# A change to a kernel

A Trainium2 kernel in Tile for eight cores. Each change is traced through the code before it is run; then its result is given, and at the end why.

## The inputs

From the reference program:

~~~python
kernel_name = 'mk_xattn_ffn_d1_seqx_r8_371e19'
~~~

The reference program's inputs, by name, type and shape, before any split over the cores:

~~~text
x: bfloat16 [32, 64, 128]
ctx_1024: bfloat16 [32, 64, 128]
L0_xattn_Wq: bfloat16 [128, 128]
L0_xattn_bq: bfloat16 [128]
L0_xattn_Wk: bfloat16 [128, 128]
L0_xattn_bk: bfloat16 [128]
L0_xattn_Wv: bfloat16 [128, 128]
L0_xattn_bv: bfloat16 [128]
L0_ffn_gate_w: bfloat16 [128, 8]
L0_ffn_gate_b: bfloat16 [8]
L0_ffn_w1: bfloat16 [8, 128, 1024]
L0_ffn_b1: bfloat16 [8, 1024]
L0_ffn_w2: bfloat16 [8, 512, 128]
L0_ffn_b2: bfloat16 [8, 128]
~~~

## The kernel

This version passes the check below.

~~~python
import numpy as np
import ml_dtypes
import concourse.bass as bass
from concourse import mybir
F32 = mybir.dt.float32
BF = mybir.dt.bfloat16
FR = mybir.dt.float32r
ALU = mybir.AluOpType
ACTF = mybir.ActivationFunctionType
S = 64
D = 128
E = 8
def input_shard_spec():
    return {
        "x": (("core_a", "core_b", "hbm"), None, None),
        "ctx_1024": (("core_a", "core_b", "hbm"), None, None),
    }
def _consts():
    s = np.arange(S)
    lam = s / S
    alpha = float(np.clip(1.0 * (1.0 + 0.5 * (1.5 - 2.0) / 2.0), 0.1, 3.0))
    beta = 2 * 1 + 1 - 2 * 1.5
    wave = 1.0 + 0.1 * np.sin(alpha * lam) * np.cos(-2.0 * lam + beta * lam**2)
    sg = lambda z: 1.0 / (1.0 + np.exp(-z))
    gate = lambda z: 0.9 * 0.5 + 0.1 * sg(z)
    msc = 0.4 * gate(0.7) + 0.3 * gate(0.8) + 0.3 * gate(0.6)
    kidx = s.astype(np.float32) + np.float32(1e-10)
    filt = np.exp(1j * 1.5 * np.arctan(np.log(kidx.astype(np.float64))))
    f3 = filt**3
    f3 = (f3 + np.conj(f3[(-s) % S])) / 2
    th = 2 * np.pi * np.outer(s, s) / S
    tr, ti = np.cos(th), -np.sin(th)
    g = f3[:, None] * np.exp(1j * th) / S
    def blk(a):
        z = np.zeros((2 * S, 2 * S))
        z[:S, :S] = a
        z[S:, S:] = a
        return z
    t = np.concatenate([blk(tr), blk(ti)], 1)
    t_hi = t.astype(ml_dtypes.bfloat16)
    t_lo = (t - t_hi.astype(np.float64)).astype(ml_dtypes.bfloat16)
    gm = np.stack([blk(g.real), blk(g.imag), -blk(g.imag)], 1)
    eye = np.eye(32)
    z = np.zeros((32, 32))
    W, X, Y, Z = [np.concatenate([eye if i == j else z for j in range(4)], 0) for i in range(4)]
    a_re, a_im = (W, -X), (X, W)
    b_re, b_im = (Y, Z), (-Z, Y)
    ap_re, ap_im = (W, X), (-X, W)
    nb_re, nb_im = (-Y, Z), (-Z, -Y)
    left = [a_re, a_im, b_re, b_im, nb_re, nb_im, ap_re, ap_im]
    sl = np.concatenate([np.concatenate([c[0] for c in left], 1), np.concatenate([c[1] for c in left], 1)], 1)
    amat = np.eye(128)
    amat[127, :] = -1.0
    amat[127, 127] = 0.0
    sel8 = np.zeros((8, 8, 128))
    for e in range(8):
        sel8[e, e] = 1.0
    wv = np.tile(wave, 2)[:, None]
    bf = lambda a: np.ascontiguousarray(a).astype(ml_dtypes.bfloat16)
    return dict(
        ca=np.concatenate([t_hi, t_lo], 1),
        cb=np.concatenate([bf(sl), bf(amat)], 1),
        cf=np.concatenate([gm.reshape(128, 384), np.eye(128), wv], 1).astype(np.float32),
        sel8=bf(sel8), msc=float(msc),
    )
def kernel(tc, ins, outs):
    nc = tc.nc
    C = _consts()
    msc = C["msc"]
    NU = 6
    x_d, c_d, out_d = ins["x"], ins["ctx_1024"], outs[0]
    with tc.sbuf_pool(name="sb", bufs=1) as sb, tc.tile_pool(name="wk", bufs=3) as wk, \
            tc.psum_pool(name="ps", bufs=1) as ps:
        def bank(shape, name, dt=F32):
            return ps.tile(shape, dt, name=name, tag="bank", bufs=4)
        def wbank(shape, name, dt=F32):
            return ps.tile(shape, dt, name=name, tag="wp", bufs=3)
        def const(name, shape, dt, eng):
            h = nc.inline_tensor(np.ascontiguousarray(C[name]), name="cst_" + name)
            t = sb.tile(shape, dt, name=name)
            eng.dma_start(out=t[:], in_=h.ap() if hasattr(h, "ap") else h[:])
            return t
        xs = sb.tile([128, 2, D], BF, name="xs")
        cs = sb.tile([128, 2, D], BF, name="cs")
        nc.sync.dma_start(out=xs[:], in_=x_d[:, :, :].rearrange("(t b) s d -> (b s) t d", t=2))
        nc.scalar.dma_start(out=cs[:], in_=c_d[:, :, :].rearrange("(t b) s d -> (b s) t d", t=2))
        warm = sb.tile([128, 512], BF, name="warm")
        tiny = sb.tile([128, 1], F32, name="tiny")
        ca = const("ca", [128, 512], BF, nc.sync)
        wqkv = sb.tile([128, 3, D], BF, name="wqkv")
        bqkv = sb.tile([128, 3], BF, name="bqkv")
        nc.sync.dma_start(out=wqkv[:, 0, :], in_=ins["L0_xattn_Wk"][:, :])
        cb = const("cb", [128, 640], BF, nc.sync)
        nc.sync.dma_start(out=wqkv[:, 1, :], in_=ins["L0_xattn_Wv"][:, :])
        nc.sync.dma_start(out=wqkv[:, 2, :], in_=ins["L0_xattn_Wq"][:, :])
        cf = const("cf", [128, 513], F32, nc.sync)
        t2 = [ca[:, 0:256], ca[:, 256:512]]
        selm, amat = cb[:, 0:512], cb[:, 512:640]
        gm = sb.tile([128, 384], FR, name="gm")
        gmr, gmi, gmn = gm[:, 0:128], gm[:, 128:256], gm[:, 256:384]
        eyef, wave = cf[:, 384:512], cf[:, 512:513]
        w1 = sb.tile([128, E, 1024], BF, name="w1")
        w1p = sb.tile([128, E, 1024], BF, name="w1p")
        w2 = sb.tile([128, E, 4, D], BF, name="w2")
        gwb = sb.tile([128, E], BF, name="gwb")
        gbb = sb.tile([1, E], BF, name="gbb")
        b2b = sb.tile([E, D], BF, name="b2b")
        def load_w1(e, n):
            nc.sync.dma_start(out=w1[:, e:e + n, :], in_=ins["L0_ffn_w1"][e:e + n, :, :].rearrange("e d f -> d e f"))
        def load_w2(e, n):
            nc.sync.dma_start(out=w2[:, e:e + n, :, :], in_=ins["L0_ffn_w2"][e:e + n, :, :].rearrange("e (p c) d -> p e c d", c=4))
        load_w1(0, 1)
        nc.sync.dma_start(out=gwb[:], in_=ins["L0_ffn_gate_w"][:, :])
        nc.sync.dma_start(out=gbb[:], in_=ins["L0_ffn_gate_b"][:].rearrange("(o e) -> o e", o=1))
        load_w1(1, 1)
        nc.sync.dma_start(out=w1p[127:128, :, :], in_=ins["L0_ffn_b1"][:, :].rearrange("(o e) f -> o e f", o=1))
        for e in (2, 4, 6):
            load_w1(e, 2)
        sel8 = const("sel8", [8, 8, 128], BF, nc.sync)
        nc.sync.dma_start(out=b2b[:], in_=ins["L0_ffn_b2"][:, :])
        load_w2(0, 4)
        load_w2(4, 4)
        half = sb.tile([128, 2], F32, name="half")
        mhalf = sb.tile([128, 2], F32, name="mhalf")
        last = sb.tile([1, 128], BF, name="last")
        bl = sb.tile([128, 3, 128], BF, name="bl")
        ytb = sb.tile([128, 2, 128], BF, name="ytb")
        ytf = sb.tile([128, 2, 128], F32, name="ytf")
        st1 = sb.tile([128, 2, 6], F32, name="st1")
        mv1 = sb.tile([128, 2, 2], F32, name="mv1")
        nrm = sb.tile([128, 2], F32, name="nrm")
        r1 = sb.tile([128, 2], F32, name="r1")
        sv = sb.tile([128, 2], F32, name="sv")
        aw = sb.tile([128, 2], F32, name="aw")
        xq = sb.tile([128, 2, D], FR, name="xq")
        t32 = sb.tile([128, 256], FR, name="t32")
        uc = sb.tile([128, 2, 256], FR, name="uc")
        ux = sb.tile([128, 2, 256], FR, name="ux")
        wkv = sb.tile([128, 2, 384], FR, name="wkv")
        wq = sb.tile([128, 2, 256], FR, name="wq")
        x2 = sb.tile([128, 2, D], F32, name="x2")
        st2 = sb.tile([128, 2, 6], F32, name="st2")
        mv2 = sb.tile([128, 2, 2], F32, name="mv2")
        r2 = sb.tile([128, 2], F32, name="r2")
        y = sb.tile([128, 2, D], F32, name="y")
        gwf = sb.tile([128, E], F32, name="gwf")
        mx = sb.tile([128, 2, 8], F32, name="mx")
        dl = sb.tile([128, 2], F32, name="dl")
        thd = sb.tile([128, 2], F32, name="thd")
        hs = sb.tile([128, 2, E], F32, name="hs")
        e1 = sb.tile([128, 2, E], F32, name="e1")
        G = sb.tile([128, 2, E], F32, name="G")
        gtb = sb.tile([8, 2, 128], BF, name="gtb")
        gB = sb.tile([128, 2, E, 128], BF, name="gB")
        yG = sb.tile([128, 2, E, 128], BF, name="yG")
        acc = sb.tile([128, D], F32, name="acc")
        lg = sb.tile([128, 2, E], F32, name="lg")
        ga = sb.tile([128, 2, E], F32, name="ga")
        gb = sb.tile([128, 2, E], F32, name="gb")
        kv1 = sb.tile([128, 384], F32, name="kv1")
        vs0 = sb.tile([128, 128], F32, name="vs0")
        mine = [sb.tile([128, D], BF, name="mine%d" % t) for t in range(2)]
        every = [sb.tile([128, 8, D], BF, name="every%d" % t) for t in range(2)]
        ov = out_d[:, :, :].rearrange("(r t b) s d -> (b s) t r d", r=8, t=2)
        pbig = ps.tile([128, 512], F32, name="pbig")
        pos = pbig[:, 0:256].rearrange("p (t d) -> p t d", t=2)
        V, A, P, T = nc.vector, nc.scalar, nc.gpsimd, nc.tensor
        def heat(n, cols=512):
            for _ in range(n):
                T.matmul(pbig[:, 0:cols], warm[:, 0:128], warm[:, 0:cols], start=True, stop=True)
        def stats(src, t, st, mv):
            V.bn_stats(out=st[:, t, :], in_=src[:, t, :])
            V.bn_aggr(out=mv[:, t, :], in_=st[:, t, :])
        folds = {}
        def fold(e, j):
            p = wbank([128, 512], "pfw")
            T.matmul(p[:], amat, w1[:, e, 512 * j:512 * j + 512], start=True, stop=True)
            folds[e, j] = p
        def fev(e, j):
            p = folds[e, j]
            A.copy(out=w1p[0:127, e, 512 * j:512 * j + 512], in_=p[0:127, :])
        tm = {}
        def prod(left, right, nm, ri, eng=None):
            if ri == 0:
                tm[nm] = (wk.tile([128, 2, 2, 128], F32, name="pr" + nm, tag="pr"),
                          wk.tile([128, 2, 2, 2, 32], F32, name="sm" + nm, tag="sm"),
                          wk.tile([128, 2, 2, 32], FR if nm[0] == "d" else F32, name="res" + nm, tag="res" + nm[0]))
            (eng or V).tensor_tensor(
                out=tm[nm][0][:, ri].rearrange("p a (j c) -> p a j c", c=32),
                in0=left.rearrange("p (a j c) -> p a j c", a=2, c=32),
                in1=right.rearrange("p (a r c) -> p a r c", a=2, r=2)[:, :, ri, :].unsqueeze(2).broadcast_to([128, 2, 4, 32]),
                op=ALU.mult)
        def psum2(nm, eng):
            pr, sm, _ = tm[nm]
            eng.tensor_tensor(out=sm[:].rearrange("p r q i c -> p r (q i c)"), in0=pr[:, :, 0, :], in1=pr[:, :, 1, :], op=ALU.add)
        def comb(nm, eng):
            _, sm, res = tm[nm]
            eng.tensor_tensor(out=res[:, :, 0, :], in0=sm[:, 0, :, 0, :], in1=sm[:, 1, :, 1, :], op=ALU.subtract)
            eng.tensor_tensor(out=res[:, :, 1, :], in0=sm[:, 0, :, 1, :], in1=sm[:, 1, :, 0, :], op=ALU.add)
        def flat(nm):
            return tm[nm][2][:].rearrange("p a r c -> p (a r c)")
        def inverse(t):
            pa = bank([128, 128], "patt%d" % t)
            o4 = pa[:].rearrange("p (a i c) -> p a i c", a=2, i=2)
            dq = tm["d%d" % t][2]
            T.matmul(pa[:], gmr, flat("d%d" % t), start=True, stop=False, skip_group_check=True)
            T.matmul(o4[:, :, 0, :], gmn, dq[:, :, 1, :], start=False, stop=False, skip_group_check=True)
            T.matmul(o4[:, :, 1, :], gmi, dq[:, :, 0, :], start=False, stop=True, skip_group_check=True)
            return pa
        def residual(t, pa):
            V.tensor_tensor(out=x2[:, t, 0:96], in0=pa[:, 0:96], in1=xs[:, t, 0:96], op=ALU.add)
            V.tensor_tensor(out=x2[:, t, 96:128], in0=xs[:, t, 96:128], in1=pa[:, 96:128], op=ALU.subtract)
        def rstd2(t):
            V.tensor_scalar(out=r2[:, t:t + 1], in0=mv2[:, t, 1:2], scalar1=1e-5, scalar2=None, op0=ALU.add)
            P.tensor_tensor(out=r2[:, t:t + 1], in0=r2[:, t:t + 1], in1=mhalf[:, 0:1], op=ALU.pow)
        def norm2(t, eng):
            eng.tensor_scalar(out=y[:, t, :], in0=x2[:, t, :], scalar1=mv2[:, t, 0:1], scalar2=r2[:, t:t + 1],
                              op0=ALU.subtract, op1=ALU.mult)
        def transpose(t):
            pyts[t] = bank([128, 128], "pyt0") if t == 0 else wbank([128, 128], "pyt1")
            T.transpose(pyts[t][:], y[:, t, :], eyef)
            A.copy(out=ytb[0:127, t, :], in_=pyts[t][0:127, :])
        pyts = {}
        plg = {}
        def ycopy(t):
            if t == 0:
                V.tensor_copy(out=ytf[0:127, t, :], in_=pyts[t][0:127, :])
            else:
                A.copy(out=ytf[0:127, t, :], in_=pyts[t][0:127, :])
        def logits(t):
            plg[t] = wbank([128, E], "plg")
            T.matmul(plg[t][:], ytf[:, t, :], gwf[:], start=True, stop=True)
        def lcopy(t):
            A.copy(out=lg[:, t, :], in_=plg[t][:])
        def top2(t):
            V.max(out=mx[:, t, :], in_=plg[t][:])
        def choose(t):
            P.tensor_tensor(out=dl[:, t:t + 1], in0=mx[:, t, 0:1], in1=mx[:, t, 1:2], op=ALU.subtract)
            P.tensor_scalar(out=hs[:, t, :], in0=lg[:, t, :], scalar1=mx[:, t, 1:2], scalar2=0.5, op0=ALU.is_ge, op1=ALU.mult)
            P.tensor_scalar(out=ga[:, t, :], in0=lg[:, t, :], scalar1=mx[:, t, 0:1], scalar2=1.0, op0=ALU.is_equal, op1=ALU.mult)
            P.tensor_tensor(out=e1[:, t, :], in0=ga[:, t, :], in1=hs[:, t, :], op=ALU.subtract)
        def weight(t):
            A.activation(out=thd[:, t:t + 1], in_=dl[:, t:t + 1], func=ACTF.Tanh, scale=0.5)
            P.tensor_scalar(out=gb[:, t, :], in0=e1[:, t, :], scalar1=thd[:, t:t + 1], scalar2=1.0, op0=ALU.mult, op1=ALU.mult)
            P.tensor_tensor(out=G[:, t, :], in0=gb[:, t, :], in1=hs[:, t, :], op=ALU.add)
        def gate_t(t):
            pgt = wbank([8, 128], "pgt")
            T.transpose(pgt[:], G[:, t, :], eyef)
            A.copy(out=gtb[:, t, :], in_=pgt[:])
        def b2term(t):
            T.matmul(pos[:, t, :], gtb[:, t, :], b2b[:], start=t == 0, stop=False, skip_group_check=True)
        def spread(t, e0, n):
            p = wbank([128, 4, 128], "pgb")
            for i in range(n):
                T.matmul(p[:, i, :], sel8[:, e0 + i, :], gtb[:, t, :], start=True, stop=True)
            A.copy(out=gB[:, t, e0:e0 + n, :], in_=p[:, 0:n, :])
            for i in range(n):
                P.tensor_tensor(out=yG[:, t, e0 + i, :], in0=ytb[:, t, :], in1=gB[:, t, e0 + i, :], op=ALU.mult)
        acts = {}
        def upg(t, e):
            act = wk.tile([128, 4, 128], BF, name="act", tag="act", bufs=7)
            wv = w1p[:, e, :].rearrange("d (h p c) -> d h p c", h=2, c=4)
            pg = bank([128, 4, 128], "pg")
            for c in range(4):
                T.matmul(pg[:, c, :], wv[:, 1, :, c], ytb[:, t, :], start=True, stop=True)
            sg = wk.tile([128, 4, 128], BF, name="sg", tag="sg", bufs=4)
            A.activation(out=sg[:], in_=pg[:], func=ACTF.Silu)
            acts[t, e] = [act, None, sg]
        def upx(t, e):
            scaled = t == 1 or e >= NU
            wv = w1p[:, e, :].rearrange("d (h p c) -> d h p c", h=2, c=4)
            px = bank([128, 4, 128], "px")
            for c in range(4):
                T.matmul(px[:, c, :], wv[:, 0, :, c], yG[:, t, e, :] if scaled else ytb[:, t, :], start=True, stop=True)
            acts[t, e][1] = px
        def mult(t, e):
            act, px, sg = acts[t, e]
            V.tensor_tensor(out=act[:], in0=px[:], in1=sg[:], op=ALU.mult)
        def down(t, e):
            act = acts[t, e][0]
            if t == 0 and e < NU:
                po = wbank([128, 128], "po")[:]
                for c in range(4):
                    T.matmul(po, act[:, c, :], w2[:, e, c, :], start=c == 0, stop=c == 3)
                pos_of[e] = po
            else:
                for c in range(4):
                    T.matmul(pos[:, t, :], act[:, c, :], w2[:, e, c, :], start=False, stop=e == E - 1 and c == 3,
                             skip_group_check=True)
        pos_of = {}
        def accumulate(e):
            src = x2[:, 0, :] if e == 0 else acc[:]
            V.scalar_tensor_tensor(out=acc[:], in0=pos_of[e], scalar=G[:, 0, e:e + 1], in1=src, op0=ALU.mult, op1=ALU.add)
        def send(t):
            V.tensor_tensor(out=mine[t][:], in0=pos[:, t, :], in1=acc[:] if t == 0 else x2[:, 1, :], op=ALU.add)
            with tc.collective(replica_groups=[list(range(8))], shared_outs=[every[t][:]], sems=1) as cc:
                (recv,) = cc.sems
                cc.remote_dma_broadcast_einops(every[t][:], mine[t][:], remote_sem=recv, repeat="R p f -> S p R f")
                cc.wait_inc(recv, 16, acquire=[every[t][:]])
            nc.sync.dma_start(out=ov[:, t], in_=every[t][:])
        ET = mybir.EngineType
        with tc.manual_schedule(engines={ET.PE, ET.Activation, ET.DVE, ET.Pool}):
            V.memset(warm[:], 0.0)
            A.activation(out=tiny[:], in_=warm[:, 0:1], func=ACTF.Silu)
            V.memset(half[:], 0.5)
            V.memset(mhalf[:], -0.5)
            V.memset(last[:], 0.0)
            V.memset(last[:, 127:128], 1.0)
            V.memset(bl[:], 0.0)
            V.memset(ytb[96:128], 1.0)
            V.memset(ytf[96:128], 1.0)
            heat(6)
            for i, n in enumerate(("k", "v", "q")):
                P.dma_start(out=bqkv[:, i:i + 1], in_=ins["L0_xattn_b" + n][:].rearrange("(p o) -> p o", o=1))
            for t in range(2):
                V.bn_stats(out=st1[:, t, :], in_=xs[:, t, :])
            for t in range(2):
                V.bn_aggr(out=mv1[:, t, :], in_=st1[:, t, :])
            V.tensor_scalar(out=r1[:], in0=mv1[:, :, 1], scalar1=1e-5, scalar2=None, op0=ALU.add)
            V.reciprocal(out=nrm[:], in_=r1[:])
            V.scalar_tensor_tensor(out=nrm[:], in0=mv1[:, :, 1], scalar=128.0, in1=nrm[:], op0=ALU.mult, op1=ALU.mult)
            P.tensor_tensor(out=nrm[:], in0=nrm[:], in1=half[:], op=ALU.pow)
            P.tensor_tensor(out=r1[:], in0=r1[:], in1=mhalf[:], op=ALU.pow)
            P.tensor_tensor(out=t32[:], in0=t2[0], in1=t2[1], op=ALU.add)
            for b in range(2):
                P.tensor_scalar(out=bl[:, :, 64 * b:64 * b + 1], in0=bqkv[:].rearrange("p (i o) -> p i o", o=1),
                                scalar1=64.0, scalar2=0.0, op0=ALU.mult, op1=ALU.add)
            pu = []
            for t in range(2):
                p = wbank([128, 256], "puc%d" % t)
                T.matmul(p[:], cs[:, t, :], t2[0], start=True, stop=False)
                T.matmul(p[:], cs[:, t, :], t2[1], start=False, stop=True)
                pu.append(p)
            A.mul(out=uc[:, 0], in_=pu[0][:], mul=msc)
            V.tensor_scalar(out=uc[:, 1], in0=pu[1][:], scalar1=msc, scalar2=None, op0=ALU.mult)
            pwk = bank([128, 2, 256], "pwk")
            T.matmul(pwk[:].rearrange("p r c -> p (r c)"), wqkv[:, 0, :], selm, start=True, stop=True)
            pwv = bank([128, 2, 128], "pwv")
            T.matmul(pwv[:], wqkv[:, 1, :], selm.rearrange("p (r c) -> p r c", r=2)[:, :, 0:128], start=True, stop=True)
            pwq = bank([128, 512], "pwq")
            T.matmul(pwq[:], wqkv[:, 2, :], selm, start=True, stop=True)
            A.activation(out=sv[:], in_=nrm[:], func=ACTF.Tanh, scale=0.5)
            A.copy(out=wkv[:, :, 0:256], in_=pwk[:])
            A.copy(out=wkv[:, :, 256:384], in_=pwv[:])
            A.copy(out=wq[:].rearrange("p r c -> p (r c)"), in_=pwq[:])
            heat(3, 256)
            V.tensor_scalar(out=sv[:], in0=sv[:], scalar1=-1.95, scalar2=-1.95, op0=ALU.mult, op1=ALU.add)
            for _ in range(10):
                V.scalar_tensor_tensor(out=sv[:], in0=sv[:], scalar=3.9, in1=sv[:], op0=ALU.add, op1=ALU.mult)
            V.tensor_scalar(out=aw[:], in0=sv[:], scalar1=-0.1 / 3.9, scalar2=0.95, op0=ALU.mult, op1=ALU.add)
            V.scalar_tensor_tensor(out=aw[:], in0=aw[:], scalar=wave, in1=r1[:], op0=ALU.mult, op1=ALU.mult)
            for t in range(2):
                V.tensor_scalar(out=xq[:, t, :], in0=xs[:, t, :], scalar1=mv1[:, t, 0:1], scalar2=aw[:, t:t + 1],
                                op0=ALU.subtract, op1=ALU.mult)
            P.tensor_copy(out=gm[:], in_=cf[:, 0:384])
            P.tensor_copy(out=gm[:], in_=cf[:, 0:384])
            def both(e, j):
                fold(e, j)
                fev(e, j)
            pkv = []
            for t in range(2):
                p = bank([128, 384], "pkv%d" % t)
                T.matmul(p[:], uc[:, t, 0:128], wkv[:, 0, :], start=True, stop=False, skip_group_check=True)
                T.matmul(p[:, 0:256], bl[:, 0, :], selm[:, 0:256], start=False, stop=False, skip_group_check=True)
                T.matmul(p[:, 256:384], bl[:, 1, :], selm[:, 0:128], start=False, stop=False, skip_group_check=True)
                T.matmul(p[:], uc[:, t, 128:256], wkv[:, 1, :], start=False, stop=True, skip_group_check=True)
                pkv.append(p)
                if t == 0:
                    A.copy(out=vs0[:], in_=p[:, 256:384])
                    both(0, 0)
                else:
                    A.copy(out=kv1[:], in_=p[:])
            both(0, 1)
            fold(1, 0)
            fold(1, 1)
            prod(pkv[0][:, 0:256], vs0[:], "m0", 0)
            prod(pkv[0][:, 0:256], vs0[:], "m0", 1)
            psum2("m0", V)
            comb("m0", V)
            for ri in range(2):
                prod(kv1[:, 0:256], kv1[:, 256:384], "m1", ri, P)
            psum2("m1", P)
            comb("m1", P)
            for t in range(2):
                pux = bank([128, 256], "pux%d" % t)
                T.matmul(pux[:], xq[:, t, :], t32[:], start=True, stop=True)
                A.copy(out=ux[:, t, :], in_=pux[:])
            fev(1, 0)
            fev(1, 1)
            pq = [None, None]
            def query(t):
                pq[t] = bank([128, 256], "pq%d" % t)
                T.matmul(pq[t][:], bl[:, 2, :], selm[:, 0:256], start=True, stop=False)
                for ri in range(2):
                    T.matmul(pq[t][:], ux[:, t, 128 * ri:128 * ri + 128], wq[:, ri, :], start=False, stop=ri == 1)
            query(0)
            both(2, 0)
            query(1)
            for e, j in ((2, 1), (3, 0), (3, 1), (4, 0)):
                both(e, j)
            prod(pq[0][:], flat("m0"), "d0", 0)
            prod(pq[0][:], flat("m0"), "d0", 1)
            psum2("d0", V)
            comb("d0", V)
            pa0 = inverse(0)
            both(4, 1)
            both(5, 0)
            heat(1)
            both(5, 1)
            prod(pq[1][:], flat("m1"), "d1", 0)
            prod(pq[1][:], flat("m1"), "d1", 1)
            residual(0, pa0)
            V.bn_stats(out=st2[:, 0, :], in_=x2[:, 0, :])
            V.bn_aggr(out=mv2[:, 0, :], in_=st2[:, 0, :])
            rstd2(0)
            psum2("d1", V)
            comb("d1", V)
            pgw = wbank([128, E], "pgw")
            T.matmul(pgw[:], amat, gwb[:], start=True, stop=False)
            T.matmul(pgw[:], last[:], gbb[:], start=False, stop=True)
            A.copy(out=gwf[:], in_=pgw[:])
            both(6, 0)
            heat(1)
            norm2(0, V)
            pa1 = inverse(1)
            transpose(0)
            residual(1, pa1)
            V.bn_stats(out=st2[:, 1, :], in_=x2[:, 1, :])
            ycopy(0)
            V.bn_aggr(out=mv2[:, 1, :], in_=st2[:, 1, :])
            heat(1)
            upg(0, 0)
            upx(0, 0)
            rstd2(1)
            logits(0)
            lcopy(0)
            upg(0, 1)
            mult(0, 0)
            top2(0)
            choose(0)
            upx(0, 1)
            both(6, 1)
            norm2(1, V)
            weight(0)
            upg(0, 2)
            mult(0, 1)
            transpose(1)
            ycopy(1)
            upx(0, 2)
            both(7, 0)
            mult(0, 2)
            upg(0, 3)
            logits(1)
            lcopy(1)
            gate_t(0)
            top2(1)
            choose(1)
            upx(0, 3)
            both(7, 1)
            mult(0, 3)
            upg(0, 4)
            down(0, 0)
            weight(1)
            upx(0, 4)
            spread(0, 6, 2)
            b2term(0)
            accumulate(0)
            mult(0, 4)
            upg(0, 5)
            down(0, 1)
            gate_t(1)
            upx(0, 5)
            accumulate(1)
            mult(0, 5)
            spread(1, 0, 4)
            upg(0, 6)
            down(0, 2)
            accumulate(2)
            units = [(t, e) for t in range(2) for e in range(8)]
            nd = 3
            for i in range(6, 16):
                upx(*units[i])
                mult(*units[i])
                if i + 1 < 16:
                    upg(*units[i + 1])
                for _ in range(2 if i in (8, 10) else 1):
                    d = units[nd]
                    down(*d)
                    if d < (0, NU):
                        accumulate(d[1])
                    nd += 1
                    if d == (0, 7):
                        send(0)
                if i == 7:
                    spread(1, 4, 4)
                    b2term(1)
            while nd < 16:
                down(*units[nd])
                nd += 1
            send(1)
~~~

## The check

Each version is built for the chip and then run in the instruction-level simulator with its race detector on. The run must end, and the outputs must be finite and agree with the reference within bounds. A version can fail by a data race, a semaphore race, a deadlock, NaN or inf, wrong values, a read of memory that it has not written, or a refusal by the build. The simulator fills memory that was never written with NaN and refuses most reads of bytes that still belong to an earlier tile. Tile gives a tile its slot at its first write; tiles of one tag take their slots in the order in which the code first writes them, while other ready work may be reordered; a deadlock over slots is found when the kernel is built.

## Change 1, to the kernel above

~~~diff
--- before.py
+++ after.py
@@ -52,22 +52,19 @@
     amat = np.eye(128)
     amat[127, :] = -1.0
     amat[127, 127] = 0.0
-    sel8 = np.zeros((8, 8, 128))
-    for e in range(8):
-        sel8[e, e] = 1.0
     wv = np.tile(wave, 2)[:, None]
     bf = lambda a: np.ascontiguousarray(a).astype(ml_dtypes.bfloat16)
     return dict(
         ca=np.concatenate([t_hi, t_lo], 1),
         cb=np.concatenate([bf(sl), bf(amat)], 1),
-        cf=np.concatenate([gm.reshape(128, 384), np.eye(128), wv], 1).astype(np.float32),
-        sel8=bf(sel8), msc=float(msc),
+        cf=np.concatenate([gm.reshape(128, 384), np.eye(128)], 1).astype(np.float32),
+        wv=wv.astype(np.float32),
+        msc=float(msc),
     )
 def kernel(tc, ins, outs):
     nc = tc.nc
     C = _consts()
     msc = C["msc"]
-    NU = 6
     x_d, c_d, out_d = ins["x"], ins["ctx_1024"], outs[0]
     with tc.sbuf_pool(name="sb", bufs=1) as sb, tc.tile_pool(name="wk", bufs=3) as wk, \
             tc.psum_pool(name="ps", bufs=1) as ps:
@@ -93,12 +90,11 @@
         cb = const("cb", [128, 640], BF, nc.sync)
         nc.sync.dma_start(out=wqkv[:, 1, :], in_=ins["L0_xattn_Wv"][:, :])
         nc.sync.dma_start(out=wqkv[:, 2, :], in_=ins["L0_xattn_Wq"][:, :])
-        cf = const("cf", [128, 513], F32, nc.sync)
+        wave = const("wv", [128, 1], F32, nc.sync)
         t2 = [ca[:, 0:256], ca[:, 256:512]]
         selm, amat = cb[:, 0:512], cb[:, 512:640]
         gm = sb.tile([128, 384], FR, name="gm")
         gmr, gmi, gmn = gm[:, 0:128], gm[:, 128:256], gm[:, 256:384]
-        eyef, wave = cf[:, 384:512], cf[:, 512:513]
         w1 = sb.tile([128, E, 1024], BF, name="w1")
         w1p = sb.tile([128, E, 1024], BF, name="w1p")
         w2 = sb.tile([128, E, 4, D], BF, name="w2")
@@ -113,10 +109,11 @@
         nc.sync.dma_start(out=gwb[:], in_=ins["L0_ffn_gate_w"][:, :])
         nc.sync.dma_start(out=gbb[:], in_=ins["L0_ffn_gate_b"][:].rearrange("(o e) -> o e", o=1))
         load_w1(1, 1)
+        cf = const("cf", [128, 512], F32, nc.sync)
+        eyef = cf[:, 384:512]
         nc.sync.dma_start(out=w1p[127:128, :, :], in_=ins["L0_ffn_b1"][:, :].rearrange("(o e) f -> o e f", o=1))
         for e in (2, 4, 6):
             load_w1(e, 2)
-        sel8 = const("sel8", [8, 8, 128], BF, nc.sync)
         nc.sync.dma_start(out=b2b[:], in_=ins["L0_ffn_b2"][:, :])
         load_w2(0, 4)
         load_w2(4, 4)
@@ -151,14 +148,11 @@
         e1 = sb.tile([128, 2, E], F32, name="e1")
         G = sb.tile([128, 2, E], F32, name="G")
         gtb = sb.tile([8, 2, 128], BF, name="gtb")
-        gB = sb.tile([128, 2, E, 128], BF, name="gB")
-        yG = sb.tile([128, 2, E, 128], BF, name="yG")
-        acc = sb.tile([128, D], F32, name="acc")
+        acc = sb.tile([128, 2, D], F32, name="acc")
         lg = sb.tile([128, 2, E], F32, name="lg")
         ga = sb.tile([128, 2, E], F32, name="ga")
         gb = sb.tile([128, 2, E], F32, name="gb")
-        kv1 = sb.tile([128, 384], F32, name="kv1")
-        vs0 = sb.tile([128, 128], F32, name="vs0")
+        kv = [sb.tile([128, 384], F32, name="kv%d" % t) for t in range(2)]
         mine = [sb.tile([128, D], BF, name="mine%d" % t) for t in range(2)]
         every = [sb.tile([128, 8, D], BF, name="every%d" % t) for t in range(2)]
         ov = out_d[:, :, :].rearrange("(r t b) s d -> (b s) t r d", r=8, t=2)
@@ -176,9 +170,9 @@
             p = wbank([128, 512], "pfw")
             T.matmul(p[:], amat, w1[:, e, 512 * j:512 * j + 512], start=True, stop=True)
             folds[e, j] = p
-        def fev(e, j):
+        def fev(e, j, copy=None):
             p = folds[e, j]
-            A.copy(out=w1p[0:127, e, 512 * j:512 * j + 512], in_=p[0:127, :])
+            (copy or A.copy)(out=w1p[0:127, e, 512 * j:512 * j + 512], in_=p[0:127, :])
         tm = {}
         def prod(left, right, nm, ri, eng=None):
             if ri == 0:
@@ -203,9 +197,9 @@
             pa = bank([128, 128], "patt%d" % t)
             o4 = pa[:].rearrange("p (a i c) -> p a i c", a=2, i=2)
             dq = tm["d%d" % t][2]
-            T.matmul(pa[:], gmr, flat("d%d" % t), start=True, stop=False, skip_group_check=True)
-            T.matmul(o4[:, :, 0, :], gmn, dq[:, :, 1, :], start=False, stop=False, skip_group_check=True)
-            T.matmul(o4[:, :, 1, :], gmi, dq[:, :, 0, :], start=False, stop=True, skip_group_check=True)
+            T.matmul(o4[:, :, 1, :], gmi, dq[:, :, 0, :], start=True, stop=False, skip_group_check=True)
+            T.matmul(pa[:], gmr, flat("d%d" % t), start=False, stop=False, skip_group_check=True)
+            T.matmul(o4[:, :, 0, :], gmn, dq[:, :, 1, :], start=False, stop=True, skip_group_check=True)
             return pa
         def residual(t, pa):
             V.tensor_tensor(out=x2[:, t, 0:96], in0=pa[:, 0:96], in1=xs[:, t, 0:96], op=ALU.add)
@@ -248,14 +242,9 @@
             T.transpose(pgt[:], G[:, t, :], eyef)
             A.copy(out=gtb[:, t, :], in_=pgt[:])
         def b2term(t):
-            T.matmul(pos[:, t, :], gtb[:, t, :], b2b[:], start=t == 0, stop=False, skip_group_check=True)
-        def spread(t, e0, n):
-            p = wbank([128, 4, 128], "pgb")
-            for i in range(n):
-                T.matmul(p[:, i, :], sel8[:, e0 + i, :], gtb[:, t, :], start=True, stop=True)
-            A.copy(out=gB[:, t, e0:e0 + n, :], in_=p[:, 0:n, :])
-            for i in range(n):
-                P.tensor_tensor(out=yG[:, t, e0 + i, :], in0=ytb[:, t, :], in1=gB[:, t, e0 + i, :], op=ALU.mult)
+            T.matmul(pos[:, t, :], gtb[:, t, :], b2b[:], start=True, stop=True)
+        def base(t):
+            V.tensor_tensor(out=acc[:, t, :], in0=acc[:, t, :], in1=pos[:, t, :], op=ALU.add)
         acts = {}
         def upg(t, e):
             act = wk.tile([128, 4, 128], BF, name="act", tag="act", bufs=7)
@@ -267,32 +256,31 @@
             A.activation(out=sg[:], in_=pg[:], func=ACTF.Silu)
             acts[t, e] = [act, None, sg]
         def upx(t, e):
-            scaled = t == 1 or e >= NU
             wv = w1p[:, e, :].rearrange("d (h p c) -> d h p c", h=2, c=4)
             px = bank([128, 4, 128], "px")
             for c in range(4):
-                T.matmul(px[:, c, :], wv[:, 0, :, c], yG[:, t, e, :] if scaled else ytb[:, t, :], start=True, stop=True)
+                T.matmul(px[:, c, :], wv[:, 0, :, c], ytb[:, t, :], start=True, stop=True)
             acts[t, e][1] = px
         def mult(t, e):
             act, px, sg = acts[t, e]
             V.tensor_tensor(out=act[:], in0=px[:], in1=sg[:], op=ALU.mult)
         def down(t, e):
             act = acts[t, e][0]
-            if t == 0 and e < NU:
-                po = wbank([128, 128], "po")[:]
-                for c in range(4):
-                    T.matmul(po, act[:, c, :], w2[:, e, c, :], start=c == 0, stop=c == 3)
-                pos_of[e] = po
-            else:
-                for c in range(4):
-                    T.matmul(pos[:, t, :], act[:, c, :], w2[:, e, c, :], start=False, stop=e == E - 1 and c == 3,
-                             skip_group_check=True)
+            po = wbank([128, 128], "po")[:]
+            for c in range(4):
+                T.matmul(po, act[:, c, :], w2[:, e, c, :], start=c == 0, stop=c == 3)
+            pos_of[t, e] = po
         pos_of = {}
-        def accumulate(e):
-            src = x2[:, 0, :] if e == 0 else acc[:]
-            V.scalar_tensor_tensor(out=acc[:], in0=pos_of[e], scalar=G[:, 0, e:e + 1], in1=src, op0=ALU.mult, op1=ALU.add)
+        def prev(t, e):
+            return x2[:, t, :] if e == 0 else acc[:, t, :]
+        def gather(t, e):
+            sc = wk.tile([128, 128], F32, name="sc", tag="sc", bufs=4)
+            A.activation(out=sc[:], in_=pos_of[t, e], func=ACTF.Identity, scale=G[:, t, e:e + 1])
+            P.tensor_tensor(out=acc[:, t, :], in0=prev(t, e), in1=sc[:], op=ALU.add)
+        def accumulate(t, e):
+            V.scalar_tensor_tensor(out=mine[t][:] if e == E - 1 else acc[:, t, :], in0=pos_of[t, e],
+                                   scalar=G[:, t, e:e + 1], in1=prev(t, e), op0=ALU.mult, op1=ALU.add)
         def send(t):
-            V.tensor_tensor(out=mine[t][:], in0=pos[:, t, :], in1=acc[:] if t == 0 else x2[:, 1, :], op=ALU.add)
             with tc.collective(replica_groups=[list(range(8))], shared_outs=[every[t][:]], sems=1) as cc:
                 (recv,) = cc.sems
                 cc.remote_dma_broadcast_einops(every[t][:], mine[t][:], remote_sem=recv, repeat="R p f -> S p R f")
@@ -309,7 +297,7 @@
             V.memset(bl[:], 0.0)
             V.memset(ytb[96:128], 1.0)
             V.memset(ytf[96:128], 1.0)
-            heat(6)
+            heat(4)
             for i, n in enumerate(("k", "v", "q")):
                 P.dma_start(out=bqkv[:, i:i + 1], in_=ins["L0_xattn_b" + n][:].rearrange("(p o) -> p o", o=1))
             for t in range(2):
@@ -317,14 +305,13 @@
             for t in range(2):
                 V.bn_aggr(out=mv1[:, t, :], in_=st1[:, t, :])
             V.tensor_scalar(out=r1[:], in0=mv1[:, :, 1], scalar1=1e-5, scalar2=None, op0=ALU.add)
-            V.reciprocal(out=nrm[:], in_=r1[:])
-            V.scalar_tensor_tensor(out=nrm[:], in0=mv1[:, :, 1], scalar=128.0, in1=nrm[:], op0=ALU.mult, op1=ALU.mult)
+            P.tensor_tensor(out=nrm[:], in0=mv1[:, :, 1], in1=r1[:], op=ALU.divide)
             P.tensor_tensor(out=nrm[:], in0=nrm[:], in1=half[:], op=ALU.pow)
-            P.tensor_tensor(out=r1[:], in0=r1[:], in1=mhalf[:], op=ALU.pow)
-            P.tensor_tensor(out=t32[:], in0=t2[0], in1=t2[1], op=ALU.add)
             for b in range(2):
                 P.tensor_scalar(out=bl[:, :, 64 * b:64 * b + 1], in0=bqkv[:].rearrange("p (i o) -> p i o", o=1),
                                 scalar1=64.0, scalar2=0.0, op0=ALU.mult, op1=ALU.add)
+            P.tensor_tensor(out=r1[:], in0=r1[:], in1=mhalf[:], op=ALU.pow)
+            P.tensor_tensor(out=t32[:], in0=t2[0], in1=t2[1], op=ALU.add)
             pu = []
             for t in range(2):
                 p = wbank([128, 256], "puc%d" % t)
@@ -339,48 +326,41 @@
             T.matmul(pwv[:], wqkv[:, 1, :], selm.rearrange("p (r c) -> p r c", r=2)[:, :, 0:128], start=True, stop=True)
             pwq = bank([128, 512], "pwq")
             T.matmul(pwq[:], wqkv[:, 2, :], selm, start=True, stop=True)
-            A.activation(out=sv[:], in_=nrm[:], func=ACTF.Tanh, scale=0.5)
+            A.activation(out=sv[:], in_=nrm[:], func=ACTF.Tanh, scale=0.5 * float(np.sqrt(128.0)))
             A.copy(out=wkv[:, :, 0:256], in_=pwk[:])
             A.copy(out=wkv[:, :, 256:384], in_=pwv[:])
             A.copy(out=wq[:].rearrange("p r c -> p (r c)"), in_=pwq[:])
-            heat(3, 256)
+            heat(2, 256)
             V.tensor_scalar(out=sv[:], in0=sv[:], scalar1=-1.95, scalar2=-1.95, op0=ALU.mult, op1=ALU.add)
             for _ in range(10):
                 V.scalar_tensor_tensor(out=sv[:], in0=sv[:], scalar=3.9, in1=sv[:], op0=ALU.add, op1=ALU.mult)
             V.tensor_scalar(out=aw[:], in0=sv[:], scalar1=-0.1 / 3.9, scalar2=0.95, op0=ALU.mult, op1=ALU.add)
-            V.scalar_tensor_tensor(out=aw[:], in0=aw[:], scalar=wave, in1=r1[:], op0=ALU.mult, op1=ALU.mult)
+            V.scalar_tensor_tensor(out=aw[:], in0=aw[:], scalar=wave[:], in1=r1[:], op0=ALU.mult, op1=ALU.mult)
             for t in range(2):
                 V.tensor_scalar(out=xq[:, t, :], in0=xs[:, t, :], scalar1=mv1[:, t, 0:1], scalar2=aw[:, t:t + 1],
                                 op0=ALU.subtract, op1=ALU.mult)
-            P.tensor_copy(out=gm[:], in_=cf[:, 0:384])
-            P.tensor_copy(out=gm[:], in_=cf[:, 0:384])
-            def both(e, j):
+            def both(e, j, copy=None):
                 fold(e, j)
-                fev(e, j)
-            pkv = []
+                fev(e, j, copy)
             for t in range(2):
                 p = bank([128, 384], "pkv%d" % t)
-                T.matmul(p[:], uc[:, t, 0:128], wkv[:, 0, :], start=True, stop=False, skip_group_check=True)
-                T.matmul(p[:, 0:256], bl[:, 0, :], selm[:, 0:256], start=False, stop=False, skip_group_check=True)
+                T.matmul(p[:, 0:256], bl[:, 0, :], selm[:, 0:256], start=True, stop=False, skip_group_check=True)
                 T.matmul(p[:, 256:384], bl[:, 1, :], selm[:, 0:128], start=False, stop=False, skip_group_check=True)
+                T.matmul(p[:], uc[:, t, 0:128], wkv[:, 0, :], start=False, stop=False, skip_group_check=True)
                 T.matmul(p[:], uc[:, t, 128:256], wkv[:, 1, :], start=False, stop=True, skip_group_check=True)
-                pkv.append(p)
-                if t == 0:
-                    A.copy(out=vs0[:], in_=p[:, 256:384])
-                    both(0, 0)
-                else:
-                    A.copy(out=kv1[:], in_=p[:])
-            both(0, 1)
+                A.copy(out=kv[t][:], in_=p[:])
+                both(0, t)
             fold(1, 0)
             fold(1, 1)
-            prod(pkv[0][:, 0:256], vs0[:], "m0", 0)
-            prod(pkv[0][:, 0:256], vs0[:], "m0", 1)
-            psum2("m0", V)
-            comb("m0", V)
-            for ri in range(2):
-                prod(kv1[:, 0:256], kv1[:, 256:384], "m1", ri, P)
-            psum2("m1", P)
-            comb("m1", P)
+            for t in range(2):
+                nm = "m%d" % t
+                for ri in range(2):
+                    prod(kv[t][:, 0:256], kv[t][:, 256:384], nm, ri, P)
+                eng = V if t == 0 else P
+                psum2(nm, eng)
+                comb(nm, eng)
+                if t == 0:
+                    P.tensor_copy(out=gm[:], in_=cf[:, 0:384])
             for t in range(2):
                 pux = bank([128, 256], "pux%d" % t)
                 T.matmul(pux[:], xq[:, t, :], t32[:], start=True, stop=True)
@@ -403,18 +383,17 @@
             psum2("d0", V)
             comb("d0", V)
             pa0 = inverse(0)
-            both(4, 1)
+            fold(4, 1)
+            fev(4, 1, V.tensor_copy)
             both(5, 0)
             heat(1)
             both(5, 1)
-            prod(pq[1][:], flat("m1"), "d1", 0)
-            prod(pq[1][:], flat("m1"), "d1", 1)
             residual(0, pa0)
             V.bn_stats(out=st2[:, 0, :], in_=x2[:, 0, :])
             V.bn_aggr(out=mv2[:, 0, :], in_=st2[:, 0, :])
             rstd2(0)
-            psum2("d1", V)
-            comb("d1", V)
+            prod(pq[1][:], flat("m1"), "d1", 0)
+            prod(pq[1][:], flat("m1"), "d1", 1)
             pgw = wbank([128, E], "pgw")
             T.matmul(pgw[:], amat, gwb[:], start=True, stop=False)
             T.matmul(pgw[:], last[:], gbb[:], start=False, stop=True)
@@ -422,79 +401,83 @@
             both(6, 0)
             heat(1)
             norm2(0, V)
-            pa1 = inverse(1)
             transpose(0)
-            residual(1, pa1)
-            V.bn_stats(out=st2[:, 1, :], in_=x2[:, 1, :])
             ycopy(0)
-            V.bn_aggr(out=mv2[:, 1, :], in_=st2[:, 1, :])
-            heat(1)
+            heat(1, 256)
+            psum2("d1", V)
+            comb("d1", V)
+            units = [(t, e) for t in range(2) for e in range(E)]
+            def step(i, lag=3):
+                upg(*units[i])
+                if i >= lag:
+                    down(*units[i - lag])
+                upx(*units[i])
+                mult(*units[i])
             upg(0, 0)
             upx(0, 0)
-            rstd2(1)
             logits(0)
             lcopy(0)
-            upg(0, 1)
-            mult(0, 0)
+            pa1 = inverse(1)
             top2(0)
             choose(0)
-            upx(0, 1)
+            residual(1, pa1)
+            mult(0, 0)
+            weight(0)
+            step(1)
             both(6, 1)
+            V.bn_stats(out=st2[:, 1, :], in_=x2[:, 1, :])
+            step(2)
+            V.bn_aggr(out=mv2[:, 1, :], in_=st2[:, 1, :])
+            rstd2(1)
+            both(7, 0)
+            step(3)
             norm2(1, V)
-            weight(0)
-            upg(0, 2)
-            mult(0, 1)
+            gather(0, 0)
+            both(7, 1)
+            step(4)
+            gate_t(0)
+            gather(0, 1)
+            step(5)
             transpose(1)
+            gather(0, 2)
+            b2term(0)
+            step(6)
             ycopy(1)
-            upx(0, 2)
-            both(7, 0)
-            mult(0, 2)
-            upg(0, 3)
+            gather(0, 3)
+            step(7)
             logits(1)
             lcopy(1)
-            gate_t(0)
             top2(1)
             choose(1)
-            upx(0, 3)
-            both(7, 1)
-            mult(0, 3)
-            upg(0, 4)
-            down(0, 0)
+            gather(0, 4)
+            step(8)
             weight(1)
-            upx(0, 4)
-            spread(0, 6, 2)
-            b2term(0)
-            accumulate(0)
-            mult(0, 4)
-            upg(0, 5)
-            down(0, 1)
+            gather(0, 5)
+            step(9)
+            base(0)
+            gather(0, 6)
             gate_t(1)
-            upx(0, 5)
-            accumulate(1)
-            mult(0, 5)
-            spread(1, 0, 4)
-            upg(0, 6)
-            down(0, 2)
-            accumulate(2)
-            units = [(t, e) for t in range(2) for e in range(8)]
-            nd = 3
-            for i in range(6, 16):
-                upx(*units[i])
-                mult(*units[i])
-                if i + 1 < 16:
-                    upg(*units[i + 1])
-                for _ in range(2 if i in (8, 10) else 1):
-                    d = units[nd]
-                    down(*d)
-                    if d < (0, NU):
-                        accumulate(d[1])
-                    nd += 1
-                    if d == (0, 7):
-                        send(0)
-                if i == 7:
-                    spread(1, 4, 4)
-                    b2term(1)
-            while nd < 16:
-                down(*units[nd])
-                nd += 1
+            step(10)
+            accumulate(0, 7)
+            send(0)
+            b2term(1)
+            step(11)
+            gather(1, 0)
+            step(12)
+            gather(1, 1)
+            step(13)
+            gather(1, 2)
+            step(14)
+            gather(1, 3)
+            upg(*units[15])
+            upx(*units[15])
+            mult(*units[15])
+            down(1, 4)
+            gather(1, 4)
+            down(1, 5)
+            gather(1, 5)
+            base(1)
+            for e in (6, 7):
+                down(1, e)
+                accumulate(1, e)
             send(1)
~~~

### Trace

1. Diff in order.
 - `_consts`: `sel8` goes, `wv` becomes its own [128,1] array, `cf` narrows to 384+128 = 512 columns.
 - Loads: `wave` is a new tile, and `cf`/`eyef` move behind `load_w1(1, 1)`.
 - Tiles: `gB`, `yG`, `vs0` go, `acc` becomes [128,2,D], `kv` is two [128,384] tiles.
 - `fev` takes a copy engine. `inverse` reorders its three matmuls.
 - `b2term` becomes `start=True, stop=True`, with a new `base`. `upx` always reads `ytb`. `down` always takes a "wp" bank.
 - `gather` is new (tag "sc", bufs=4). `accumulate` writes `mine` at e=7. `send` loses its add.
 - Main body: `divide` on Pool, `pow` moved, Tanh scale changed, the pkv group reordered, m0 products on Pool, one `gm` copy, V evacuates fold (4,1), and the expert schedule is rewritten around `step`.

2. Names and constants. Are all moved names written before use? `const("wv", [128, 1], ...)` finds `C["wv"]`, and `scalar=wave[:]` slices the tile. `cf` is loaded before the manual schedule opens, so `gm` and every transpose follow it in code. `vs0`, `kv1`, `pkv`, `sel8`, `NU` have no use left. Tile orders each reader behind the DMA. Closed.

3. Normalisation values. Old: nrm = sqrt(128·var/(var+eps)), tanh(0.5·nrm). New: `op=ALU.divide` gives var/(var+eps), `pow` gives the root, and the scale carries `0.5 * sqrt(128.0)`. Equal. The divide reads `r1` before the in-place `pow` on `r1`, and Tile tracks both. Operands are SBUF, so Pool may read them. The Trainium skill does not say whether Pool takes divide; `pow` on Pool runs in the passing code, so a small doubt remains.

4. pkv group. Does `p[:, 256:384]` with `start=False` add to stale data? The first matmul, `p[:, 0:256]` with `start=True`, clears the bits of the whole 2 KiB bank on the quadrants written, as the Trainium skill's PSUM page states. Columns 256–383 therefore have clear bits and are overwritten; the two `uc` matmuls then add over all 384. The sum is the same four terms.

5. `inverse`. The first matmul writes `o4[:, :, 1, :]`, columns 32–63 and 96–127, with start. A strided output sets bits on addressed columns only. `pa[:]` with gmr then adds on those columns and overwrites 0–31 and 64–95; gmn adds on the latter. Each column ends with its two terms. The output spans all 128 partitions, so no quadrant is left out. Closed.

6. pbig. `heat` ends before b2term(0). b2term(0) writes columns 0–127 and base(0) reads them; b2term(1) clears bits and writes 128–255, leaving the other data intact. Could b2term(1) on PE collide with base(0) on V in the one bank? Tile serialises same-bank accesses of two engines within a tensor, and base(0) stands earlier in code. Nothing accumulates across the two starts.

7. Indices. step(i) does down(i-3): step 3 gives (0,0) and gather(0,0) follows; step 7 gives (0,4), gather(0,4) follows; step 10 gives (0,7), accumulate(0,7) writes `mine[0]`. Step 11 gives (1,0), step 14 gives (1,3); (1,4) to (1,7) follow by hand. Each `pos_of[t, e]` exists before its reader. `acc[:, 0]` is first written by gather(0,0) from x2; base(0) comes after gather(0,5), gather(0,6) after base(0). For t=1: gathers 0–5, base(1), accumulate 6, accumulate 7 into `mine[1]`. Every expert and the b2 term enters once.

8. Data for unit 8, (1,0): `ytb[:, 1]` is written by transpose(1) after step 5. G[:,1] comes from weight(1) after step 8, and its first reader is gate_t(1) after step 9. Folds: (6,1) precedes step 6, (7,1) precedes step 4. Both halves of all eight experts are folded.

9. Slots of "wp", three. Does any fourth write precede, in code, the last read of its slot? Around the middle the order is po(0,1), pgt0, po(0,2), pyt1, po(0,3), po(0,4), plg1, po(0,5), po(0,6), pgt1, po(0,7), po(1,0). Three places before pyt1 is po(0,1): gather(0,1) is before step 5. Before po(0,4) at step 7 it is po(0,2): gather(0,2) is before step 6. Before plg1 it is pyt1, whose late reader ycopy(1) stands before step 7. Before po(0,6) it is po(0,4): gather(0,4) is before step 8. Before po(1,0) it is po(0,6): gather(0,6) is before step 10. At the end (1,6) needs (1,3), gathered. Earlier, folds (1,0) and (1,1) are held past the products, but no wp tile is written until fev reads them. No cycle.

10. Slots of "bank", four: pq0, pq1, patt0, pyt0, pg0, px0, patt1, pg1, px1, pg2, px2. Four places before pg0 is pq0, read by d0 products; before px0 it is pq1, read by d1 products before. Before patt1 it is patt0, read by residual(0). Before pg1 it is pyt0, whose reader ycopy(0) is earlier. Before pg2 it is px0: mult(0,0) is before step 1. Before px2 it is patt1: residual(1) is before too. Later pairs rotate with mult between. With every wait pointing backwards in code, in-order queues advance.

11. "act" has 7 slots with lag 3, at the tail four pending; "sg" and "sc" have four, each read soon after. "pr" has three for m0, m1, d0, d1: d1 follows the reads of m0.

12. New engine work. `A.activation(... Identity, scale=G[:, t, e:e + 1])` reads PSUM and a [128,1] fp32 scale: legal on ScalarE, and the activation page lists identity among the functions with shipped tables. Pool's add reads SBUF `sc`, `acc`, `x2`; m0 products read SBUF `kv`. V.tensor_copy of fold (4,1) reads PSUM and writes SBUF bf16. accumulate's one PSUM tensor input is within VectorE's limit. None gives Pool a PSUM operand.

13. send(0) now has Pool gathers after it. Could a receive wait on Pool hang? Every core sends `mine[0]` from work ahead of that wait, and no receive depends on later gathers; each send has its own `sems=1`. At worst a delay. The sync DMA out still follows `acquire`.

14. Forecast: no fault follows from the lines. The riskiest new access is `inverse` writing `pa[:]` with `start=False` over half-set bits; the whole-bank clear by the first `start=True` closes it. A remaining doubt is Pool's divide at the build.

Verdict before the run: it passes the check (chance of passing: 86 in 100).

### Result

The version was refused by the build.

~~~text
AssertionError: tensor_tensor on nc.gpsimd: divide with in0 dt.float32, in1 dt.float32 and out dt.float32 has no Pool-engine datapath: with a floating-point out the Pool engine runs only pow, or add, subtract and mult on floating-point inputs (neuron-cc: NCC_IBIR766 "the Pool engine only supports pow/add/subtract/mult for float TensorTensor", or NCC_IXCG966 / NCC_IXCG083 when in0 is a 32- or 64-bit integer); use nc.vector.tensor_tensor
~~~

## Why change 1 failed

Another version passed the same check. Against the failing version:

~~~diff
--- before.py
+++ after.py
@@ -304,9 +304,10 @@
                 V.bn_stats(out=st1[:, t, :], in_=xs[:, t, :])
             for t in range(2):
                 V.bn_aggr(out=mv1[:, t, :], in_=st1[:, t, :])
+            V.reciprocal(out=nrm[:], in_=mv1[:, :, 1])
+            V.scalar_tensor_tensor(out=nrm[:], in0=mv1[:, :, 1], scalar=1e-5, in1=nrm[:], op0=ALU.add, op1=ALU.mult)
             V.tensor_scalar(out=r1[:], in0=mv1[:, :, 1], scalar1=1e-5, scalar2=None, op0=ALU.add)
-            P.tensor_tensor(out=nrm[:], in0=mv1[:, :, 1], in1=r1[:], op=ALU.divide)
-            P.tensor_tensor(out=nrm[:], in0=nrm[:], in1=half[:], op=ALU.pow)
+            P.tensor_tensor(out=nrm[:], in0=nrm[:], in1=mhalf[:], op=ALU.pow)
             for b in range(2):
                 P.tensor_scalar(out=bl[:, :, 64 * b:64 * b + 1], in0=bqkv[:].rearrange("p (i o) -> p i o", o=1),
                                 scalar1=64.0, scalar2=0.0, op0=ALU.mult, op1=ALU.add)
~~~

The message names one instruction: a `tensor_tensor` on `nc.gpsimd` with `divide` and float32 for both inputs and the output. Only one line fits: `P.tensor_tensor(out=nrm[:], in0=mv1[:, :, 1], in1=r1[:], op=ALU.divide)`, where `P` is `nc.gpsimd` and `nrm`, `mv1` and `r1` are all F32 tiles. The rule comes from the message: with a floating-point output the Pool engine runs only `pow`, or `add`, `subtract` and `mult` on floating-point inputs. The assertion fires as the instruction is built, so nothing later was tested.

The first kernel formed this quotient on VectorE, with `V.reciprocal(out=nrm[:], in_=r1[:])` and a `V.scalar_tensor_tensor`. The change moved it to Pool.

The repair removes the divide. VectorE takes the reciprocal of the variance and multiplies it by variance plus 1e-5, giving (var+eps)/var. Pool's `pow` then uses `mhalf`, so the exponent −0.5 turns this into sqrt(var/(var+eps)). That is the value intended, and Pool keeps only an operation the message allows, so the fault is cured. The new form does divide by the bare variance, so a row of zero variance would now meet a reciprocal of zero; that case is not run here.

On a chip. The build refuses this version, so no program exists and nothing reaches a chip.

The trace in hindsight. Step 3 reached the line and checked its algebra and its memory, "Operands are SBUF, so Pool may read them", but not its operation. It wrote "The Trainium skill does not say whether Pool takes divide", then leaned on "`pow` on Pool runs in the passing code". One permitted operation does not license another. Step 14 repeated the doubt and still forecast a pass.

The printed first kernel offered a hint: its Pool `tensor_tensor` calls use `mult`, `add`, `subtract` and `pow`, while the quotient was made by `V.reciprocal` and a multiply. That was a hint, not proof; the rule itself is stated in the message.

Step 9's order holds: its list begins at po(0,1), after po(0,0) and the fold of `both(7, 1)`, and each predecessor it names is the tile three places earlier. Step 13 supposes a receive wait that stands on Pool. By default `cc.wait_inc` executes nothing and holds no engine; this core's later accesses to `every[t]` wait for the count, and the gathers are not among them, so they are not even delayed by it. Steps 4 to 13 turn on instructions that the code issues after the refused one, so this run does not test them.

To carry over. When a change moves a floating-point `tensor_tensor` to Pool, check its `op` against what Pool runs (`pow`, `add`, `subtract`, `mult`, by this message), as well as its memory and its algebra.
